# A change to a kernel

A Trainium2 kernel in raw Bass. Each change is traced through the code before it is run; then its result is given, and at the end why.

## The inputs

From the reference program:

~~~python
kernel_name = 'mk_sandwich_d1_jaxref_r4_55cc02'
~~~

The reference program's inputs, by name, type and shape:

~~~text
L0_attn_query: float32 [2, 2048, 256]
L0_attn_key_param: float32 [1, 32, 256]
L0_attn_Wq: float32 [256, 256]
L0_attn_bq: float32 [256]
L0_attn_Wk: float32 [256, 256]
L0_attn_bk: float32 [256]
L0_attn_Wv: float32 [256, 256]
L0_attn_bv: float32 [256]
L0_attn_Wo: float32 [256, 256]
L0_attn_bo: float32 [256]
L0_ffn_slot_query: float32 [1, 16, 256]
L0_ffn_d_Wq: float32 [256, 256]
L0_ffn_d_Wk: float32 [256, 256]
L0_ffn_d_Wv: float32 [256, 256]
L0_ffn_d_Wo: float32 [256, 256]
L0_ffn_d_bq: float32 [256]
L0_ffn_d_bk: float32 [256]
L0_ffn_d_bv: float32 [256]
L0_ffn_d_bo: float32 [256]
L0_ffn_c_Wq: float32 [256, 256]
L0_ffn_c_Wk: float32 [256, 256]
L0_ffn_c_Wv: float32 [256, 256]
L0_ffn_c_Wo: float32 [256, 256]
L0_ffn_c_bq: float32 [256]
L0_ffn_c_bk: float32 [256]
L0_ffn_c_bv: float32 [256]
L0_ffn_c_bo: float32 [256]
L0_ffn_e_ln_g: float32 [16, 256]
L0_ffn_e_ln_b: float32 [16, 256]
L0_ffn_e_W1: float32 [16, 256, 1024]
L0_ffn_e_b1: float32 [16, 1024]
L0_ffn_e_Wg: float32 [16, 256, 1024]
L0_ffn_e_bg: float32 [16, 1024]
L0_ffn_e_W2: float32 [16, 1024, 256]
L0_ffn_e_b2: float32 [16, 256]
~~~

## The kernel

This version passes the check below. Parts that the changes do not touch are left out, as marked.

~~~python
from contextlib import ExitStack
import concourse.bass as bass
from concourse import mybir
ALU = mybir.AluOpType
ACT = mybir.ActivationFunctionType
F32 = mybir.dt.float32
BF16 = mybir.dt.bfloat16
I32 = mybir.dt.int32
AX_X = mybir.AxisListType.X
P = 128
D = 256
C = D // P
NB, L = 2, 2048
NH, DH = 16, 16
# ... lines 15 to 17 left out
TG = 4
GT = TG * P
NG = NB * L // GT
GB = L // GT
KT = L // P
HR = TG * NH
# ... lines 24 to 29 left out
def build(nc, A, out):
    with ExitStack() as ctx:
# ... lines 32 to 57 left out
        scr = tuple(a.rearrange("p (h j s) -> p h j s", h=NH, j=KT) for a in (arena[:, 4096:12288], scr1[:, :]))
# ... lines 59 to 97 left out
        vrep = sb("vrep", [P, NH, DH])
# ... lines 99 to 102 left out
        mv = sb("mv", [P, 3, TG, 2])
# ... lines 104 to 110 left out
        above = sb("above", [P, TG * 512], BF16)
# ... lines 112 to 164 left out
        spare = above[:, :].bitcast(F32)
# ... lines 166 to 210 left out
        rst = [sem(f"rst{k}") for k in range(3)]
        y_ready = sem("y_ready")
        yT_ps = sem("yT_ps")
# ... lines 214 to 228 left out
        signed = sem("signed")
# ... lines 230 to 487 left out
        def _(pool):
# ... lines 489 to 519 left out
            def roots(k, i):
                if k == 2 and not (isinstance(i, int) and i == 0):
# ... lines 522 to 528 left out
                pool.tensor_tensor(shift[:, k, :], shift[:, k, :], rstd[:, k, :], ALU.mult).then_inc(rst[k], 1)
            def values(g, tiles=range(TG)):
                b = g // GB
                for t in tiles:
                    if g > 0:
                        pool.wait_ge(h_ps, g * TG + (t + 1 - TG))
                    pool.tensor_tensor(bdh[:, t, :].rearrange("p (j e) -> p j e", e=DH),
                                       vrep[:, g * TG + t - b * NH, :].unsqueeze(1).broadcast_to([P, 4, DH]),
                                       jmask[:, :].unsqueeze(2).broadcast_to([P, 4, DH]),
                                       ALU.mult).then_inc(bd_ready, 1)
            def lower(i, b):
                hold(tau_ready, i + 1)
                z3 = scr[b][:, :, bass.ds(i * TG - b * KT, TG), :]
                pool.tensor_tensor(z3, z3, tauf[:, :].rearrange("p (h t) -> p h t", h=NH).unsqueeze(3)
                                   .broadcast_to([P, NH, TG, NS]), ALU.subtract).then_inc(lowered, 1)
            def subtract(i, b):
                hold(cum, i * 3 + 3)
                for u in range(2):
                    h = slice(u * NH // 2, (u + 1) * NH // 2)
                    pool.tensor_tensor(d[:, :].rearrange("p (h t s) -> p h t s", h=NH, t=TG)[:, h, :, :],
                                       scr[b][:, h, bass.ds(i * TG - b * KT, TG), :],
                                       tau[:, :].rearrange("p (h t) -> p h t", h=NH)[:, h, :].unsqueeze(3)
                                       .broadcast_to([P, NH // 2, TG, NS]), ALU.subtract).then_inc(diff, 1)
# ... lines 552 to 619 left out
                j, lo, hi = portions[k]
                w = k % 3
                hold(c_mean, j * TG + hi)
                if k >= LONE + 3:
                    hold(c_out, k - 2)
                elif k >= 3:
                    hold(c_norm, tiles_by(k - 3))
                pool.tensor_scalar(veps[:, w, lo:hi], mv[:, w, lo:hi, 1], EPS, None, ALU.add).then_inc(c_vare, 1)
                if j >= LONE:
                    pool.wait_ge(c_vare, k + LONE + 1)
                    pool.tensor_tensor(rstd[:, w, lo:hi], veps[:, w, lo:hi], mhalf[:, lo:hi], ALU.pow).then_inc(c_root, 1)
                    return
                pool.tensor_scalar(shift[:, w, lo:hi], mv[:, w, lo:hi, 0], -1.0, None, ALU.mult).then_inc(c_vare, 1)
                pool.wait_ge(c_vare, k * 2 + 2)
                pool.tensor_tensor(rstd[:, w, lo:hi], veps[:, w, lo:hi], mhalf[:, lo:hi], ALU.pow).then_inc(c_root, 1)
                pool.wait_ge(c_root, k + 1)
                pool.tensor_tensor(shift[:, w, lo:hi], shift[:, w, lo:hi], rstd[:, w, lo:hi], ALU.mult).then_inc(c_rst, 1)
            weigh(0, 0)
            weigh(1, 1)
            for j in range(2, NG):
                weigh(j, j % 2)
                out_roots(j - 2)
            for k in range(NG - 2, len(portions)):
                out_roots(k)
        @block.scalar
        def _(act):
            for dst, src, s in first_by_scalar[:-5]:
                act.dma_start(dst, src).then_inc(s, 16)
            def scaled(k, t, dst, src):
                return act.activation(dst, src, ACT.Identity, bias=shift[:, k, t:t + 1], scale=rstd[:, k, t:t + 1])
            def norm_y(i, guard=True, tiles=range(TG)):
                act.wait_ge(rst[0], i + 1)
                if guard:
                    act.wait_ge(yT_ps, i)
                for t in tiles:
                    scaled(0, t, y[:, t, :], xin[:, t, :]).then_inc(y_ready, 1)
            def put_yT(i, guard=True):
                act.wait_ge(yT_ps, i + 1)
                if guard:
                    act.wait_ge(z_ps, i * TG)
                for c in range(C):
                    act.activation(yT[:, c, :], bT[c][:, :], ACT.Copy, bias=1.0).then_inc(yT_sb, 1)
            def put_scores(i, b, tiles):
                for t in tiles:
                    act.wait_ge(z_ps, i * TG + (t + 1))
                    act.activation(scr[b][:, :, bass.ds(i * TG + (t - b * KT), 1), :].rearrange("p h o s -> p (h o) s"),
                                   bZ[t % 2][:, :].rearrange("p (h s) -> p h s", h=NH), ACT.Copy).then_inc(z_sb, 1)
            def clamp(i, halves=range(2)):
                for u in halves:
                    half = slice(u * 1024, (u + 1) * 1024)
                    act.wait_ge(diff, i * 2 + (u + 1))
                    act.activation(d[:, half], d[:, half], ACT.Relu).then_inc(relued, 1)
# ... lines 672 to 686 stand in the diff
                act.wait_ge(a_ps, n + 1)
                if n >= 2:
                    act.wait_ge(h_ps, n - 1)
                act.activation(aT[:, n % 2, :], bA[n % 2][:, :], ACT.Relu).then_inc(a_sb, 1)
            def take_h(n):
                act.wait_ge(h_ps, n + 1)
                if n >= 2:
                    act.wait_ge(o_ps, n - 1)
                act.activation(hoT[:, n % 2, :, :].rearrange("p m n -> p (m n)"), psH, ACT.Copy).then_inc(h_sb, 1)
            def take_o(n):
                g = n // TG
                act.wait_ge(o_ps, n + 1)
                if n % TG == 0 and g >= 2:
                    act.wait_ge(x_new, g - 1)
                act.activation(o[:, g % 2, n % TG, :], psO, ACT.Copy).then_inc(o_sb, 1)
            def norm_o(g, tiles=range(TG)):
                act.wait_ge(rst[1], g + 1)
                for t in tiles:
                    scaled(1, t, o[:, g % 2, t, :], o[:, g % 2, t, :]).then_inc(o_norm, 1)
            def second_norm(g):
                act.wait_ge(rst[2], g + 1)
                if g >= GB:
                    act.wait_ge(g_ps, 2 * (g - GB) + 2)
                for t in range(TG):
                    scaled(2, t, yn[:, (g % GB) * TG + t, :], x[:, g * TG + t, :]).then_inc(yn_ready, 1)
            def put_norm(g):
                act.wait_ge(ynT_ps, g + 1)
                for c in range(C):
                    act.activation(ynT[:, g, c, :], bT[c][:, :], ACT.Copy, bias=1.0).then_inc(ynT_sb, 1)
            def put_slot_scores(g):
                at = (g % GB) * GT
                for m in range(2):
                    act.wait_ge(s_ps, g * 2 + (m + 1))
                    act.activation(s_all[:, m, at:at + GT], bT[m][:, :], ACT.Copy).then_inc(s_sb, 1)
            def exponential(m):
                act.wait_ge(maxed, NMX)
                act.activation(s_all[:, m, :], s_all[:, m, :], ACT.Exp, bias=nmax[:, m:m + 1],
                               accum_out=ssum[:, m:m + 1]).then_inc(exped, 1)
            def exponential_of_part(late, m):
                act.wait_ge(maxed, NMX + (13 if late else 6))
                half = slice(2 * GT, 4 * GT) if late else slice(0, 2 * GT)
                act.activation(s_all[:, m, half], s_all[:, m, half], ACT.Exp, bias=nmax[:, m:m + 1],
                               accum_out=(ssum if late else asum)[:, m:m + 1]).then_inc(exped, 1)
            def fading():
                act.wait_ge(maxed, NMX + 13)
                act.activation(fade[:, :], fade[:, :], ACT.Exp).then_inc(exped, 1)
            def put_probabilities(n):
                act.wait_ge(pT_ps, n + 1)
                if n >= 2:
                    act.wait_ge(g_ps, n - 1)
                act.activation(pT[:, n % 2, :], (bZ[1] if n < KT // 2 else bA[n % 2])[:, :], ACT.Copy).then_inc(pT_sb, 1)
# ... lines 738 to 742 left out
            put_scores(0, 0, range(TG))
            put_yT(1)
            put_scores(1, 0, range(2))
            with act.Fori(0, GB - 2) as i:
                clamp(i)
                mark(i)
                norm_y(i + 2)
                put_scores(i + 1, 0, range(2, TG))
                put_yT(i + 2)
                put_scores(i + 2, 0, range(2))
                signs(i, 0)
            clamp(2)
            mark(2)
            norm_y(4)
            put_scores(3, 0, range(2, TG))
            put_yT(4)
            put_scores(4, 1, range(2))
            signs(2, 0)
            clamp(3)
            mark(3)
            norm_y(5)
            put_scores(4, 1, range(2, TG))
            put_yT(5)
            signs(3, 0)
            put_scores(5, 1, range(2))
            take_a(0)
            take_a(1)
            clamp(4, range(1))
            take_h(0)
            clamp(4, range(1, 2))
            take_a(2)
            take_h(1)
            take_o(0)
            norm_y(6)
            put_scores(5, 1, range(2, TG))
            put_yT(6)
            take_a(3)
            take_h(2)
            take_o(1)
            take_h(3)
            take_o(2)
            signs(4, 1)
            put_scores(6, 1, range(2))
            clamp(5, range(1))
            take_o(3)
            take_a(4)
            clamp(5, range(1, 2))
            take_a(5)
            take_h(4)
            take_a(6)
            take_h(5)
            norm_y(7, tiles=range(2))
            take_o(4)
            norm_o(0)
            put_scores(6, 1, range(2, TG))
            take_a(7)
            norm_y(7, tiles=range(2, TG))
            take_h(6)
            take_o(5)
# ... lines 802 to 816 stand in the diff
            take_h(9)
            take_o(8)
            put_scores(7, 1, range(2, TG))
            take_a(11)
            take_h(10)
# ... lines 822 to 849 stand in the diff
                if KT < n <= 2 * KT:
                    take_h(n - 1)
                if n == 18:
                    second_norm(2)
                if n == 19:
                    norm_o(3)
                    put_norm(2)
                if n == 20:
                    put_slot_scores(2)
                if n == 21:
                    second_norm(3)
                if n == 22:
                    put_norm(3)
                if n == 23:
                    put_slot_scores(3)
                if n in (25, 26):
                    exponential(n - 25)
                if 27 <= n < 34:
                    put_probabilities(n - 27)
                if n in (22, 27, 30):
                    norm_o(n // TG - 1)
                if n in (29, 31):
                    second_norm(4 if n == 29 else 5)
                if n in (30, 32):
                    put_norm(4 if n == 30 else 5)
                if n == 33:
                    second_norm(6)
                if n in (31, 33):
                    put_slot_scores(4 if n == 31 else 5)
            put_probabilities(7)
            for m in range(2):
                exponential_of_part(False, m)
            norm_o(7)
            put_probabilities(8)
            put_probabilities(9)
            put_norm(6)
            put_probabilities(10)
            second_norm(7)
            put_slot_scores(6)
            put_norm(7)
            put_probabilities(11)
            put_slot_scores(7)
            for m in range(2):
                exponential_of_part(True, m)
            fading()
            for n in range(12, 16):
                put_probabilities(n)
            act.preload_act_table(ACT.Silu)
            with act.Fori(0, NE) as e:
                act.wait_ge(pred, e + 1)
                act.activation(gate, pre, ACT.Silu).then_inc(silued, 1)
            def exps(j, q):
# ... lines 902 to 936 left out
        def _(pe):
            def turn_y(i):
# ... lines 939 to 944 left out
                mm.then_inc(yT_ps, 1)
# ... lines 946 to 951 left out
                    for c in range(C):
                        mm = pe.matmul(bZ[t % 2][:, :], yT[:, c, t * P:(t + 1) * P], Wz[:, c, :],
                                       start=(c == 0), stop=(c == C - 1))
                    mm.then_inc(z_ps, 1)
            def turn_a(n):
                b = n // KT
                if n % KT == 0:
                    pe.wait_ge(settled, b + 1)
                if n >= 2:
                    pe.wait_ge(a_sb, n - 1)
                w = scr[b].rearrange("p h j s -> p h (j s)")
                for k in range(4):
                    mm = pe.transpose(bA[n % 2][:, k * P:(k + 1) * P], w[:, n - b * NH, k * P:(k + 1) * P], ident[:, :])
                mm.then_inc(a_ps, 1)
            def mix(n):
                pe.wait_ge(a_sb, n + 1)
                pe.wait_ge(bd_ready, n + 1)
                if n >= 1:
                    pe.wait_ge(h_sb, n)
                quarter = aT[:, n % 2, :].rearrange("p (m a n) -> p m a n", m=2, a=2)
                for a in range(2):
                    mm = pe.matmul(psH[64 * a:64 * a + 64, :], bdh[:, n % TG, :], quarter[:, :, a, :],
                                   start=True, stop=True)
                mm.then_inc(h_ps, 1)
            def project(n):
                pe.wait_ge(h_sb, n + 1)
                if n >= 1:
                    pe.wait_ge(o_sb, n)
                if n < KT:
                    pe.matmul(psO, ones3[:, :], ab3[:, :], start=True, stop=False)
                for m in range(2):
                    mm = pe.matmul(psO, hoT[:, n % 2, m, :], aWo[:, m, :], start=(m == 0 and n >= KT), stop=(m == 1))
                mm.then_inc(o_ps, 1)
            def heads_step(n, lo, hi):
                if n < hi:
                    turn_a(n)
                if lo < n <= hi:
                    mix(n - 1)
                if n >= lo + 2:
                    project(n - 2)
            def heads_of(g, steps=range(TG + 2)):
                for t in steps:
                    heads_step(g * TG + t, g * TG, g * TG + TG)
            def turn_norm(g):
                gb = g % GB
                pe.wait_ge(yn_ready, (g + 1) * TG)
                if g == 0:
                    pe.wait_ge(yT_sb, 2 * NG)
                else:
                    pe.wait_ge(s_sb, 2 * g)
                for t in range(TG):
# ... lines 1003 to 1011 stand in the diff
                    mm.then_inc(s_ps, 1)
            def turn_p(n):
                b, k = n // (KT // 2), n % (KT // 2)
                if n in (0, 8, 12):
                    pe.wait_ge(exped, {0: 2, 8: 4, 12: 6}[n])
                if 1 <= n < 8:
                    pe.wait_ge(pT_sb, n)
                if n >= 10:
                    pe.wait_ge(pT_sb, n - 1)
                ps = bZ[1] if n < 8 else bA[n % 2]
                for u in range(2):
                    for m in range(2):
                        mm = pe.transpose(ps[:, (u * 2 + m) * P:(u * 2 + m + 1) * P],
                                          s_all[:, m, (2 * k + u) * P:(2 * k + u + 1) * P], ident[:, :])
                mm.then_inc(pT_ps, 1)
            def mix_p(n):
                pe.wait_ge(pT_sb, n + 1)
                if n == 8:
                    pe.wait_ge(o_sb, 2 * KT)
                if n == 12:
                    pe.wait_ge(part, 2)
                first, end = ((0, KT) if n < 8 else (0, 8) if n < 12 else (8, KT))
                for u in range(2):
                    kt = 2 * (n % (KT // 2)) + u
                    for c in range(C):
                        mm = pe.matmul((bZ[0] if n < 8 else bank[7])[:, c * 2 * P:(c + 1) * 2 * P], yn[:, kt, c::C],
                                       pT[:, n % 2, u * 2 * P:(u + 1) * 2 * P],
                                       start=(kt == first and c == 0), stop=(kt == end - 1 and c == C - 1))
                mm.then_inc(g_ps, 1)
            def to_slots(b, step):
                pe.wait_ge(dve_part, PREP + b * MS + (S_GT, S_ZM, S_H, S_SLOT)[step])
                if step == 0:
                    for m in range(2):
                        for c in range(C):
                            mm = pe.matmul(bZ[0][:, m * P:(m + 1) * P], gT[:, c, m, :], dWv[:, c, m * P:(m + 1) * P],
                                           start=(c == 0), stop=(c == C - 1))
                elif step == 1:
                    if b == 0:
                        for m in range(2):
                            mm = pe.matmul(bZ[1][:, m * NE:(m + 1) * NE], zm[:, m, :], sel[:, :], start=True, stop=True)
                    else:
                        for m in range(2):
                            mm = pe.matmul(bZ[1][:, m * NE:(m + 1) * NE], za[:, m, :], sel[:, :], start=(m == 0), stop=False)
                        for m in range(2):
                            mm = pe.matmul(bZ[1][:, m * NE:(m + 1) * NE], zm[:, m, :], sel[:, :], start=False, stop=(m == 1))
                elif step == 2:
                    for m in range(2):
                        mm = pe.matmul(bZ[0][0:NE, 0:D], hT[:, m, :], dWo[:, m, :], start=(m == 0), stop=(m == 1))
                else:
                    for c in range(C):
                        pe.transpose(bZ[1][:, c * NE:(c + 1) * NE], slot[:, c::C], ident[0:NE, 0:NE])
                        mm = pe.transpose(bZ[1][:, 32 + c * NE:32 + (c + 1) * NE], hid[:, c::C], ident[0:NE, 0:NE])
                mm.then_inc(pe_part, 1)
            def keep_clock(bk, times):
                idle = chain[:, :, :].rearrange("p r k -> p (r k)")
                for _ in range(times):
                    pe.matmul(bank[bk][:, :], idle[:, 0:P], idle, start=True, stop=True)
# ... lines 1069 to 1085 left out
                mm.then_inc(pe_part, 1)
            turn_weight(aWq, 5)
            pe.wait_ge(dve_part, M_MISC)
            for m in range(2):
                for c in range(C):
                    mm = pe.matmul(bank[4][:, m * NS:(m + 1) * NS], aWk[:, c, m * P:(m + 1) * P], kpT[:, c, :],
                                   start=(c == 0), stop=(c == 1))
            mm.then_inc(pe_part, 1)
            turn_y(0)
            pe.wait_ge(dve_part, M_KQ)
            for c in range(C):
                for m in range(2):
                    mm = pe.matmul(bZ[c][:, m * 256:(m + 1) * 256], aWqT[:, m, c, :], bdK[:, m, :, :],
                                   start=True, stop=True)
            mm.then_inc(pe_part, 1)
            pe.wait_ge(dve_part, M_WZ)
            scores_of(0, range(2))
            pe.wait_ge(w_in1, 16 * N_W1)
            turn_weight(dWk, 5)
            for m in range(2):
                for c in range(C):
                    mm = pe.matmul(bank[4][:, 64 + m * NE:64 + (m + 1) * NE], dWq[:, c, m * P:(m + 1) * P], sqT[:, c, :],
                                   start=(c == 0), stop=(c == 1))
            mm.then_inc(pe_part, 1)
            for m in range(2):
                pe.matmul(bank[6][:, 0:D], aKT4[:, m, :], aWv[:, m, :], start=(m == 0), stop=False)
            pe.matmul(bank[6][:, 0:D], ones1, bvrow, start=False, stop=True).then_inc(pe_part, 1)
            turn_y(1)
            scores_of(0, range(2, TG))
            pe.wait_ge(dve_part, M_DQ)
            for c in range(C):
                for m in range(2):
                    mm = pe.matmul(bank[4][:, c * D + m * P:c * D + (m + 1) * P], dWkT[:, m, c, :], bdQ[:, m, :, :],
                                   start=True, stop=True)
            mm.then_inc(pe_part, 1)
            scores_of(1, range(2))
            for i in range(GB):
                scores_of(i + 1, range(2, TG))
                turn_y(i + 2)
                scores_of(i + 2, range(2))
            pe.wait_ge(dve_part, PREP)
            sum_moved(0)
            keep_clock(7, 8)
            heads_of(0, range(3))
            scores_of(5, range(2, TG))
            turn_y(6)
            heads_of(0, range(3, 5))
            scores_of(6, range(2))
            heads_of(0, range(5, TG + 2))
            heads_of(1, range(3))
            scores_of(6, range(2, TG))
            heads_of(1, range(3, 4))
# ... lines 1138 to 1157 stand in the diff
                    turn_norm(2)
                if n == 20:
                    slot_scores(2)
                if n == 22:
                    turn_norm(3)
                if n == 23:
                    slot_scores(3)
                    pe.wait_ge(w_in2, 16 * N_W2)
                if 27 <= n < 35:
                    turn_p(n - 27)
                if 28 <= n < 35:
                    mix_p(n - 28)
                if n in (30, 32):
                    turn_norm(4 if n == 30 else 5)
                if n in (31, 33):
                    slot_scores(4 if n == 31 else 5)
            turn_p(7)
            mix_p(6)
            mix_p(7)
            turn_p(8)
            turn_p(9)
            mix_p(8)
            turn_norm(6)
            turn_p(10)
            mix_p(9)
            slot_scores(6)
            turn_norm(7)
            turn_p(11)
            mix_p(10)
            slot_scores(7)
            mix_p(11)
            to_slots(0, 0)
            pe.wait_ge(q_in, 16)
            pe.wait_ge(s_sb, 2 * NG)
            for m in range(2):
                for c in range(C):
                    pe.transpose(bT[0][:, (m * 2 + c) * P:(m * 2 + c + 1) * P], cWq[:, c, m * P:(m + 1) * P], ident[:, :])
            for g, rows_ in ((0, b1), (1, bg)):
                mm = pe.transpose(bT[1][:, g * P:(g + 1) * P], rows_, ident[:, :])
            mm.then_inc(turned, 1)
            to_slots(0, 1)
            pe.wait_ge(part, 2)
            for m in range(2):
                for c in range(C):
                    mm = pe.matmul(psH[:, m * P:(m + 1) * P], gT[:, c, m, :], dWv[:, c, m * P:(m + 1) * P],
                                   start=(c == 0), stop=(c == C - 1))
            mm.then_inc(part_ps, 1)
            pe.wait_ge(pT_sb, 12)
            turn_p(12)
            turn_p(13)
            mix_p(12)
            to_slots(0, 2)
# ... lines 1210 to 1218 left out
            for step, times in enumerate((5, 4, 3, 15)):
                keep_clock(1, times)
                to_slots(1, step)
            keep_clock(1, 4)
# ... lines 1223 to 1267 left out
            for e in range(NE):
# ... lines 1269 to 1273 left out
                if e == NE - 1:
                    keep_clock(1, 4)
                shrink(e)
            keep_clock(1, 3)
            sum_down(NE - 1)
            keep_clock(1, 2)
# ... lines 1280 to 1353 left out
        def _(v):
# ... lines 1355 to 1416 left out
            own(spread(bdK[:, 0, :, :], aKT[:, 0, :], masks), wait=False)
            spread(bdK[:, 1, :, :], aKT[:, 1, :], masks).then_inc(dve_part, 1)
            for m in range(2):
                own(v.tensor_copy(aKT4[:, m, :].rearrange("p (j s) -> p j s", j=4),
                                  aKT[:, m, :].unsqueeze(1).broadcast_to([P, 4, NS])), wait=False)
            v.wait_ge(pe_part, M_WZ)
            own(v.tensor_copy(Wz[:, 0, :], bZ[0][:, :]), wait=False)
            v.tensor_copy(Wz[:, 1, :], bZ[1][:, :]).then_inc(dve_part, 1)
            def fold_dispatch():
                v.wait_ge(pe_part, M_DK)
                raised(1, dWkT, bank[5][:, :], DBK, lambda r_: r_.then_inc(dve_part, 1))
                v.wait_ge(pe_part, M_DQ)
                for m in range(2):
                    own(v.tensor_scalar(dQT[:, m, :], bank[4][:, 64 + m * NE:64 + (m + 1) * NE], bcol[:, DBQ, m:m + 1], None,
                                        ALU.add), wait=m == 1)
                own(spread(bdQ[:, 0, :, :], dQT[:, 0, :], masks), wait=False)
                spread(bdQ[:, 1, :, :], dQT[:, 1, :], masks).then_inc(dve_part, 1)
                v.wait_ge(pe_part, M_V)
                v.tensor_copy(vrep[:, :, :].rearrange("p h e -> p (h e)"), bank[6][:, 0:D]).then_inc(dve_part, 1)
            def keep_dispatch():
                v.wait_ge(pe_part, M_WD)
                v.tensor_copy(Wd[:, :, :].rearrange("p c n -> p (c n)"), bank[4][:, :]).then_inc(dve_part, 1)
            rows = [P, NH, TG, NS]
            d3 = d[:, :].rearrange("p (h t s) -> p h t s", h=NH, t=TG)
            a3 = above[:, :].rearrange("p (h t s) -> p h t s", h=NH, t=TG)
            a2 = above[:, :].rearrange("p (r s) -> p r s", s=NS)
            rcnt3 = rcnt[:, :].rearrange("p (h t) -> p h t", h=NH).unsqueeze(3).broadcast_to(rows)
            def sort_top(i, tiles):
                for t in tiles:
                    hold(z_sb, i * TG + (t + 1))
                    for h in range(NH):
                        mx = v.max(top[:, h * TG + t, :], bZ[t % 2][:, h * NS:(h + 1) * NS])
                    mx.then_inc(topped, 1)
            def threshold(i):
                v.wait_ge(topped, i * TG + TG)
                flat = top[:, :, :].rearrange("p r k -> p (r k)")
                v.tensor_tensor_scan(flat, chain[:, :, :].rearrange("p r k -> p (r k)"), flat, 0.0,
                                     ALU.mult, ALU.add).then_inc(cum, 1)
                v.wait_ge(cum, i * 3 + 1)
                v.scalar_tensor_tensor(out=top[:, :, :], in0=top[:, :, :], scalar=-1.0,
                                       in1=rk[:, :].unsqueeze(1).broadcast_to([P, HR, TOP]),
                                       op0=ALU.add, op1=ALU.mult).then_inc(cum, 1)
                v.wait_ge(cum, i * 3 + 2)
                v.tensor_reduce(tau[:, :], top[:, :, :], AX_X, ALU.max).then_inc(cum, 1)
            def scores_at(i, b):
                return scr[b][:, :, bass.ds(i * TG - b * KT, TG), :]
            def steps_ahead(i, b):
                return i * NW if b == 0 else GB * NW + (i - GB) * (NW + 1)
            def count(i, b, marks):
                v.wait_ge(relued, i * 2 + 2)
                v.tensor_reduce(exc[:, :], d3, AX_X, ALU.add).then_inc(newton, 1)
# ... lines 1468 to 1474 stand in the diff
            def fold_marks(i):
                for k, half in enumerate((NS // 2, NS // 4)):
                    if k > 0:
                        v.wait_ge(folded, 2 * i + k)
                    v.tensor_tensor(a2[:, :, 0:half], a2[:, :, 0:half], a2[:, :, half:2 * half], ALU.add).then_inc(folded, 1)
                v.wait_ge(folded, 2 * i + 2)
                v.tensor_reduce(cnt[:, :], a2[:, :, 0:NS // 4], AX_X, ALU.add).then_inc(newton, 1)
            def new_threshold(i, at, joined=-1):
                v.wait_ge(newton, at)
                v.tensor_scalar(cnt[:, :], cnt[:, :], 1.0, None, ALU.max).then_inc(newton, 1)
                v.wait_ge(newton, at + 1)
                v.reciprocal(rcnt[:, :], cnt[:, :]).then_inc(newton, 1)
                v.wait_ge(newton, at + 2)
                v.scalar_tensor_tensor(out=rcnt[:, :], in0=exc[:, :], scalar=-1.0, in1=rcnt[:, :],
                                       op0=ALU.add, op1=ALU.mult).then_inc(newton, 1)
                if not (isinstance(i, int) and i == 0):
                    v.wait_ge(lowered, i)
                if joined >= 0:
                    join_add(joined)
                v.wait_ge(newton, at + 3)
                v.tensor_tensor(tauf[:, :], tau[:, :], rcnt[:, :], ALU.add).then_inc(tau_ready, 1)
            def settle(i, b, marks, joined=-1):
                new_threshold(i, steps_ahead(i, b) + (2 if marks else 3), joined)
                v.tensor_reduce(tot[:, 0, bass.ds(i - b * GB, 1)], cnt[:, :], AX_X, ALU.add).then_inc(newton, 1)
            def half_rows(a, u):
                return a[:, :].rearrange("p (h t) -> p h t", h=NH)[:, u * NH // 2:(u + 1) * NH // 2, :].unsqueeze(3)\
                    .broadcast_to([P, NH // 2, TG, NS])
            def finish_last():
                i = NG - 1
                z3 = scores_at(i, 1)
                part_of = lambda a, u: a[:, u * NH // 2:(u + 1) * NH // 2, :, :]
                v.wait_ge(cum, i * 3 + 3)
                for u in range(2):
                    v.tensor_tensor(part_of(d3, u), part_of(z3, u), half_rows(tau, u), ALU.subtract).then_inc(diff, 1)
                for u in range(2):
                    v.wait_ge(relued, i * 2 + (u + 1))
                    v.tensor_reduce(exc[:, u * HR // 2:(u + 1) * HR // 2], part_of(d3, u), AX_X, ALU.add).then_inc(newton, 1)
                output_statistics(2)
                v.wait_ge(marked, GB + 1)
                fold_marks(i)
                new_threshold(i, steps_ahead(i, 1) + 3)
                v.wait_ge(tau_ready, i + 1)
                for u in range(2):
                    v.tensor_tensor(part_of(z3, u), part_of(z3, u), half_rows(tauf, u), ALU.subtract).then_inc(lowered, 1)
                v.tensor_reduce(tot[:, 0, GB - 1:GB + 1], cnt[:, :].rearrange("p (u r) -> p u r", u=2), AX_X, ALU.add)\
                    .then_inc(newton, 1)
                v.wait_ge(signed, NG - 1)
                v.tensor_scalar(tot[:, 1, 0:GB - 1], ahead[:, GB:NG - 1], float(HR * NS), 0.5, ALU.add, ALU.mult)
            def check(b):
                n = GB + b
                v.wait_ge(newton, steps_ahead(GB * (b + 1) - 1, b) + NW + b)
                v.wait_ge(signed, GB * (b + 1) + b)
# ... lines 1527 to 1539 left out
                with v.If(v.value_load(flagi[0:1, 0:1]) > 0):
                    left_over = (work[:, 4096:6144].rearrange("p (h t s) -> p h t s", h=NH, t=TG), d3)[b]
# ... lines 1542 to 1580 left out
            def join(g):
                join_add(g)
                join_statistics(g)
            def join_add(g):
                v.wait_ge(o_norm, g * TG + TG)
                tiles = x[:, g * TG:(g + 1) * TG, :]
                v.tensor_tensor(tiles, tiles, o[:, g % 2, :, :], ALU.add).then_inc(x_new, 1)
            def join_statistics(g):
                v.wait_ge(x_new, g + 1)
                if g > 0:
                    v.wait_ge(rst[2], g)
                statistics(2, g, lambda t: x[:, g * TG + t, :])
# ... lines 1593 to 1665 left out
                    v.wait_ge(slots, s0 + 5)
                    v.bn_stats(sstats[:, :], slot).then_inc(smean, 1)
                    v.wait_ge(smean, 2 * b + 1)
                    v.bn_aggr(smv[:, :], sstats[:, :]).then_inc(smean, 1)
                    v.wait_ge(smean, 2 * b + 2)
                    v.wait_ge(srst, 2 * b + 2)
                    v.tensor_scalar(hid, slot, smv[:, 0:1], srstd[:, 0:1], ALU.subtract, ALU.mult).then_inc(slots, 1)
                    v.wait_ge(slots, s0 + 6)
                    v.tensor_tensor(hid, hid, lng, ALU.mult).then_inc(slots, 1)
                    v.wait_ge(slots, s0 + 7)
                    v.tensor_tensor(hid, hid, lnb, ALU.add).then_inc(dve_part, 1)
                else:
                    v.wait_ge(pe_part, p0 + D_T)
                    v.tensor_copy(slotT[:, :, b, :], bZ[1][:, 0:32].rearrange("p (c e) -> p c e", c=C)).then_inc(slots, 1)
                    v.tensor_copy(hidT[:, :, b, :], bZ[1][:, 32:64].rearrange("p (c e) -> p c e", c=C)).then_inc(dve_part, 1)
                    v.wait_ge(slots, s0 + NSL)
            NW = 6
            NSL = 8
            first_statistics(1)
            v.wait_ge(bo_in, 32)
            own(split3(ab3[:, :], bo3))
            sort_top(0, range(2))
            fold_dispatch()
            sort_top(0, range(2, TG))
            threshold(0)
            keep_dispatch()
            def batch_of_scores(i, b):
                first_statistics(i + 2)
                sort_top(i + 1, range(2))
                count(i, b, True)
                settle(i, b, True)
                sort_top(i + 1, range(2, TG))
                threshold(i + 1)
            batch_of_scores(0, 0)
            with v.Fori(1, GB - 1) as i:
                batch_of_scores(i, 0)
            batch_of_scores(GB - 1, 0)
            check(0)
            v.wait_ge(x_in, 16)
            for i in range(GB, NG - 1):
                g = i - GB
                if GB < i < NG - 2:
                    first_statistics(i + 2)
                v.wait_ge(cum, i * 3 + 3)
                sort_top(i + 1, range(2))
                if g > 0:
                    output_statistics(g - 1)
                count(i, 1, False)
                settle(i, 1, False, g - 1)
                if g > 0:
                    join_statistics(g - 1)
# ... lines 1717 to 1726 stand in the diff
                if n == 19:
                    join_add(3)
                if n == 20:
                    join_statistics(3)
                if n == 21:
                    group_maximum(0)
                    group_maximum(1)
                if n == 22:
                    group_maximum(2)
                if n == 24:
                    group_maximum(3)
                    batch_maximum()
                if n == 22:
                    v.wait_ge(w_in2, 16 * N_W2)
                    own(v.tensor_tensor(sq[:, :], sq[:, :], dbo, ALU.add))
                if n in (23, 28):
                    join(4 if n == 23 else 5)
                if n == 32:
                    group_maximum(4)
                if n == 32:
                    join(6)
            group_maximum(5)
            early_maximum()
            to_slots(0, 0)
            join(7)
            group_maximum(6)
            group_maximum(7)
            late_maximum()
            to_slots(0, 1)
            keep_early_sums()
            to_slots(0, 2)
            merge()
            to_slots(0, 3)
            v.wait_ge(turned, 1)
            raised(2, cWqT, bT[0][:, :], CBQ, lambda r_: own(r_, wait=False))
            v.tensor_copy(bT1.rearrange("p e g j -> p g e j"), bT[1][:, 0:2 * P].rearrange("p (g e j) -> p g e j", g=2, j=J))\
                .then_inc(hbias, 1)
            v.wait_ge(hbias, 1)
            to_slots(0, 4)
            for step in range(5):
                to_slots(1, step)
            for b in range(NB):
                own(v.tensor_tensor(slotT[:, :, b, :], slotT[:, :, b, :], b2T, ALU.add), wait=b == NB - 1)
            def keep_down(e):
                v.wait_ge(down_ps, e + 1)
                v.tensor_copy(dn, bank[6][:, 0:D]).then_inc(dn_sb, 1)
            def add_down(e):
                v.wait_ge(dnT_ps, e + 1)
                v.tensor_tensor(newT[:, :, :, bass.ds(e, 1)].rearrange("p c b o -> p c (b o)"),
                                bank[7][:, 0:C * NB].rearrange("p (c b) -> p c b", c=C),
                                slotT[:, :, :, bass.ds(e, 1)].rearrange("p c b o -> p c (b o)"), ALU.add).then_inc(down_sb, 1)
# ... lines 1778 to 1817 left out
            def keep_values(b):
                v.wait_ge(pe_part, CP + (5, 7)[b])
                r_ = v.scalar_tensor_tensor(out=Vc[:, b, :, :], in0=cbo[:, :].unsqueeze(1).broadcast_to([P, 2, D]),
                                            scalar=1.0 / NH, in1=bank[(4, 3)[b]][:, :].rearrange("p (m n) -> p m n", m=2),
# ... lines 1822 to 1922 left out
~~~

## The check

Each version is built for the chip and then run in the instruction-level simulator with its race detector on. The run must end, and the outputs must be finite and agree with the reference within bounds. A version can fail by a data race, a semaphore race, a deadlock, NaN or inf, wrong values, a read of memory that it has not written, or a refusal by the build. The simulator fills memory that was never written with NaN and refuses most reads of bytes that still belong to an earlier tile.

## Change 1, to the kernel above

~~~diff
--- before.py
+++ after.py
@@ -672,15 +672,21 @@
             def mark(i):
                 act.wait_ge(relued, i * 2 + 2)
                 act.activation(above[:, :], d[:, :], ACT.Sign).then_inc(marked, 1)
-            def last_signs():
-                for u in range(2):
+            unread = y[:, :, :].rearrange("p t d -> p (t d)").bitcast(BF16)
+            def last_signs(halves=range(2)):
+                for u in halves:
+                    act.wait_ge(signed, NG - 1)
                     act.wait_ge(lowered, NG + u)
-                    act.activation(above[:, u * 1024:(u + 1) * 1024].rearrange("p (h t s) -> p h t s", h=NH // 2, t=TG),
+                    act.activation(unread[:, u * 1024:(u + 1) * 1024].rearrange("p (h t s) -> p h t s", h=NH // 2, t=TG),
                                    scr[1][:, u * NH // 2:(u + 1) * NH // 2, KT - TG:KT, :], ACT.Sign, bias=tiny[:, 0:1],
                                    accum_out=ahead[:, NG - 1 + u:NG + u]).then_inc(signed, 1)
             def signs(i, b):
                 act.wait_ge(lowered, i + 1)
-                act.activation(above[:, :].rearrange("p (h t s) -> p h t s", h=NH, t=TG),
+                if isinstance(i, int) and i > GB:
+                    act.wait_ge(yT_ps, NG)
+                    act.wait_ge(signed, i)
+                table = unread if isinstance(i, int) and i > GB else above[:, :]
+                act.activation(table.rearrange("p (h t s) -> p h t s", h=NH, t=TG),
                                scr[b][:, :, bass.ds(i * TG - b * KT, TG), :], ACT.Sign, bias=tiny[:, 0:1],
                                accum_out=ahead[:, bass.ds(i, 1)]).then_inc(signed, 1)
             def take_a(n):
@@ -802,15 +808,17 @@
             put_yT(7)
             take_h(7)
             take_o(6)
+            put_scores(7, 1, range(1))
             second_norm(0)
-            put_scores(7, 1, range(2))
+            put_scores(7, 1, range(1, 2))
             take_o(7)
             take_a(8)
+            clamp(6, range(1))
             put_norm(0)
-            clamp(6)
-            signs(5, 1)
+            clamp(6, range(1, 2))
             take_a(9)
             take_h(8)
+            signs(5, 1)
             norm_o(1)
             put_slot_scores(0)
             take_a(10)
@@ -822,28 +830,29 @@
             take_o(9)
             take_h(11)
             take_o(10)
+            take_a(12)
             second_norm(1)
-            take_a(12)
-            signs(6, 1)
+            clamp(7, range(1))
             take_o(11)
-            put_norm(1)
-            clamp(7, range(1))
             take_a(13)
-            take_h(12)
             clamp(7, range(1, 2))
             mark(7)
-            put_slot_scores(1)
+            take_h(12)
+            put_norm(1)
             take_a(14)
             take_h(13)
             take_o(12)
+            signs(6, 1)
             take_a(15)
             take_h(14)
             take_o(13)
+            last_signs(range(1))
             take_h(15)
+            take_o(14)
+            last_signs(range(1, 2))
+            take_o(15)
             norm_o(2)
-            take_o(14)
-            last_signs()
-            take_o(15)
+            put_slot_scores(1)
             for n in range(KT, 2 * KT + 2):
                 if n < 2 * KT:
                     take_a(n)
@@ -1003,9 +1012,9 @@
                     for c in range(C):
                         mm = pe.transpose(bT[c][:, t * P:(t + 1) * P], yn[:, gb * TG + t, c::C], ident[:, :])
                 mm.then_inc(ynT_ps, 1)
-            def slot_scores(g):
+            def slot_scores(g, halves=range(2)):
                 pe.wait_ge(ynT_sb, 2 * (g + 1))
-                for m in range(2):
+                for m in halves:
                     for c in range(C):
                         mm = pe.matmul(bT[m][:, :], Wd[:, c, m * P:(m + 1) * P], ynT[:, g, c, :],
                                        start=(c == 0), stop=(c == C - 1))
@@ -1138,20 +1147,20 @@
             turn_y(7)
             heads_of(1, range(4, 5))
             scores_of(7, range(2))
-            turn_norm(0)
             heads_of(1, range(5, TG + 2))
             heads_of(2, range(1))
+            turn_norm(0)
+            heads_of(2, range(1, 2))
             slot_scores(0)
-            heads_of(2, range(1, 3))
+            heads_of(2, range(2, 3))
             scores_of(7, range(2, TG))
             heads_of(2, range(3, TG + 2))
-            heads_of(3, range(1))
+            heads_of(3, range(2))
             turn_norm(1)
-            heads_of(3, range(1, 2))
-            slot_scores(1)
             heads_of(3, range(2, TG + 2))
+            slot_scores(1, range(1))
             sum_moved(1)
-            keep_clock(2, 5)
+            slot_scores(1, range(1, 2))
             for n in range(KT, 2 * KT + 2):
                 heads_step(n, KT, 2 * KT)
                 if n == 19:
@@ -1468,7 +1477,7 @@
                 if marks:
                     v.wait_ge(marked, i + 1)
                 else:
-                    v.wait_ge(signed, i)
+                    v.wait_ge(signed, min(i, GB + 1))
                     v.tensor_scalar(above[:, :], d[:, :], 0.0, None, ALU.is_gt).then_inc(newton, 1)
                     v.wait_ge(newton, steps_ahead(i, b) + 2)
                 fold_marks(i)
@@ -1717,10 +1726,10 @@
                 sort_top(i + 1, range(2, TG))
                 threshold(i + 1)
             finish_last()
-            join_add(2)
             check(1)
-            join_statistics(2)
+            v.wait_ge(rst[1], 3)
             output_statistics(3)
+            join(2)
             v.wait_ge(abo_in, 16)
             for n in range(KT + 2, 2 * KT + 2):
                 keep_output(n - 2)
~~~

### Trace

1. Inventory of the hunks, in order.
 - ACT `last_signs`/`signs`: the output of tiles 5, 6 and 7 moves from `above` to `unread` (`y` as BF16). New waits on `signed` and `yT_ps`.
 - ACT first order hunk: `put_scores(7)` and `clamp(6)` are split and `signs(5,1)` moves later.
 - ACT second order hunk: `take_a(12)` and `clamp(7)` are earlier. `put_norm(1)`, `signs(6,1)`, `norm_o(2)` and `put_slot_scores(1)` are later, and `last_signs` is split.
 - PE `slot_scores(g, halves)`: banks bT[m], semaphore `s_ps`.
 - PE order: `turn_norm(0)`, `turn_norm(1)` and the slot scores move, and `keep_clock(2, 5)` goes.
 - DVE `count`: waits `min(i, GB + 1)`.
 - DVE tail: `join_add(2)` leaves its place before `check(1)`. A wait on `rst[1]` >= 3 is added, and `output_statistics(3)` runs before `join(2)`.

2. Shape of `unread`. `y` holds TG*D = 1024 elements per partition. It is normalised from `xin` and goes through the same transposes into bT as `yn`; `sb` defaults evidently give F32, whose 4096 bytes are 2048 BF16 elements. The full `signs` view is 16*4*32 = 2048, and each half is 1024. ScalarE may write BF16 to SBUF. The declaration of `y` is left out.

3. Is `y` still being read when `signs(5,1)` writes it? The last reader is `turn_y(7)`, whose `mm.then_inc(yT_ps, 1)` makes the count 8. `act.wait_ge(yT_ps, NG)` waits for 8. That also covers ACT's own write by `norm_y(7)`, since PE read it first. Whether another name overlays `y` is in left-out lines.

4. Writes after writes in `unread`. `signs(5)` waits `signed` >= 5 and makes it 6. `signs(6)` waits 6 and makes it 7. Each `last_signs` half waits 7. The halves write columns 0:1024 and 1024:2048, which are disjoint, and `ahead` columns 7 and 8. The total is 9, and `check(1)` waits GB*2+1 = 9. The counts agree.

5. Can DVE now overwrite `above` too early? Signs 0..4 write `above` (4 > GB is false). `count(4)` waits 4, and signs 0..3 are finished. `count(5)` waits 5, so `signs(4)` is finished. `count(6)` waits 5 and no later sign touches `above`. `mark(7)` waits `relued` 16, which needs `diff` 16 from `finish_last`. That comes after `settle(6)` waited on `newton` for the fold, so the fold's reads are over. `marked` reaches 5 = GB+1, as `finish_last` expects.

6. `finish_last` reads `ahead[:, GB:NG - 1]`, columns 4..6, after `signed` >= 7; `signs(6)` supplies the seventh. It needs `lowered` 7 from Pool, and DVE itself waits for `lowered` 7 before adding 8 and 9. No cycle here.

7. First ACT/PE stretch. PE runs `scores_of(7, range(2))`, project(7), turn_a(8), then `turn_norm(0)`, which needs `yn_ready` 4. ACT gives it in `second_norm(0)`, before `take_a(8)`. Project(7) needs `o_sb` 7 from `take_o(6)`, already issued. `put_norm(0)` then finds `ynT_ps` 1. PE's next step is turn_a(9) (`a_sb` 8) and mix(8) (`a_sb` 9), fed by `take_a(8)`. Then `slot_scores(0)` finds `ynT_sb` 2. `take_a(9)` and `take_h(8)` are thus met before `signs(5,1)`. `norm_o(1)` needs `output_statistics(1)`, which needs `z_sb` 30 and `o_sb` 8, both earlier on ACT. This stretch advances.

8. Second stretch. PE: project(11) needs `h_sb` 12 and `o_sb` 11, then turn_a(12), turn_a(13), mix(12), `turn_norm(1)`. ACT issues `take_h(11)`, `take_o(10)`, `take_a(12)` first. `second_norm(1)` needs `rst[2]` 2, from `join_statistics(1)` after `settle(6)`; that needs `relued` 14 and `o_norm` 8, both earlier. `clamp(7)` needs DVE's `diff` 15 and 16, then `take_h(12)` sees h_ps 13 and `put_norm(1)` sees ynT_ps 2. PE issues mix(12) before `turn_norm(1)`, matching. `take_o(12)` needs `x_new` 2, given inside `settle(6)`.

9. Last stretch. `last_signs(range(1))` needs `lowered` 8; DVE needs `o_sb` 12, `marked` 5 and `signed` only after its lowering. `take_o(14)` precedes the second half, letting PE reach project(15). `take_o(15)`, `norm_o(2)` and `put_slot_scores(1)` follow. The latter needs s_ps 3 and 4. PE gives 3 before `sum_moved(1)` and 4 after it. `sum_moved(1)` depends on DVE's `check(1)`, which needs `signed` 9, issued earlier on ACT. The removed `join_add(2)` before `check(1)` would have needed `norm_o(2)`; it now comes later, so no printed wait closes a loop.

10. `slot_scores` halves. The increment stands inside the `for m` loop, so each half gives one. m=0 writes bT[0] after `ynT_sb` 4, when `put_norm(1)` has read both banks; m=1 writes bT[1] while ACT may read bT[0]. The banks differ. The removed `keep_clock` holds no wait.

11. `output_statistics(3)` ahead of `join(2)`. `mv[:, 1]` was read by Pool's root for group 2, and `v.wait_ge(rst[1], 3)` covers that. Question: may Pool's group-3 root overwrite `shift[:, 1]` and `rstd[:, 1]` while `norm_o(2)` reads them? Formerly `o_norm` 12 was waited for before these statistics, and now it is not. Only the k == 2 branch of `roots` is visible as guarded.

12. Pool's program is unchanged. The former DVE order was `join_statistics(2)` then `output_statistics(3)`, so Pool most naturally runs roots(2, 2) before roots(1, 3). Root (2, 2) consumes statistics made after `join_add(2)` waited `o_norm` 12. Under that order, roots(1, 3) is issued only after `norm_o(2)` ended. The Pool call list is left out, so this remains the main exposure; no printed line shows the reverse.

13. `o` slots: group 3 writes `o[:, 1]` and `norm_o(2)` works in `o[:, 0]`. Group 4 output comes through `keep_output(16)`, after `join(2)` on DVE with its `x_new` 3 waited for by `join_statistics(2)`. PE's project(17) waits for `o_sb` 17, supplied there. This closes.

14. Weighing. No certain fault follows from the printed lines. The riskiest new access is the group-3 write of `shift`/`rstd` against `norm_o(2)`, closed by `v.wait_ge(o_norm, g * TG + TG)` in `join_add` if Pool keeps the old order. Next is the reuse of `y`, closed by `act.wait_ge(yT_ps, NG)`. The forecast is a pass, with a data race as the main alternative.

Verdict before the run: it passes the check (chance of passing: 73 in 100).

### Result

The version passed the check.

## Why change 1 passed

A near version failed with a data race:

~~~text
RaceCondition: Single-core race (core 0)
WRITE(mv) without proper synchronization with prior op READ(mv) which is Pool instruction #115, but this WRITE is only synchronized with Pool instructions through #114.
Prior Instruction I-513 :  PL TensorScalarPtr out=[dt.float32@veps_set+4:[[12, 128], [1, 4]]] in=[dt.float32@mv_set+9:[[24, 128], [2, 4]], 0.00001] op0=AluOpType.add reverse0=False op1=AluOpType.bypass reverse1=False apply_transpose=False is_tensor_scalar_addr=False is_scalar_tensor_tensor=False is_tensor_tensor_scan=False negate_second_output=False  update:S[vare1]++1
[cut]
~~~

From that version to this one:

~~~diff
--- before.py
+++ after.py
@@ -1728,4 +1728,5 @@
             finish_last()
             check(1)
+            v.wait_ge(rst[1], 3)
             output_statistics(3)
             join(2)
~~~

The easiest break is at the tail of DVE's program. `join_add(2)` used to stand before `check(1)`, and `output_statistics(3)` came after `join_statistics(2)`. `join_add` carries `v.wait_ge(o_norm, g * TG + TG)`, here 12. `norm_o(2)` supplies that count only after `act.wait_ge(rst[1], g + 1)`, here 3, so the old order also put Pool's root for output group 2 before the next write of `mv[:, 1]`.

The changed order runs `output_statistics(3)` before `join(2)`, so that wait now comes too late. The new `v.wait_ge(rst[1], 3)` replaces it.

The near version lacks exactly that line. The message reports a WRITE of `mv` against Pool instruction #115, synchronised only through #114. The Pool read is `mv_set+9` with four elements at step 2. `mv` is `[P, 3, TG, 2]`, so slot 1 starts at 8 and its variances at 9, and the update is `vare1`. The message does not print the writer; `output_statistics(3)` is the likely one.

The rule comes from the message: a write needs synchronisation with another engine's earlier read of the same bytes. `rst[1]` is raised by the last multiply in `roots`, after the read of `mv`.

On a chip. No chip run of this version is shown, and a pass in the simulator leaves that open.

The trace in hindsight. The forecast was right. Step 11 decided it: it names `mv[:, 1]`, Pool's root for group 2 and the added wait on `rst[1]`. Step 14 ranks `shift`/`rstd` against `norm_o(2)` as the riskiest access, whereas the near version's run failed on `mv`, which step 11 had already closed.

Step 12 rests on Pool's left-out call list. The pass settles its doubt for the simulator's race check, without printing the order. Step 9's dependence of `sum_moved(1)` on `check(1)`, step 2's dtype of `y` and step 3's possible overlay of `y` also rest on left-out lines; the pass shows no failure from them.

To carry over. When a statistics write is moved ahead of a join, check whether the join's wait was also what ordered the write after another engine's read of the same slot, and whether a wait on that reader's later semaphore takes its place.
